# A change to a kernel

A Trainium2 kernel in raw Bass. Each change is traced through the code before it is run; then its result is given, and at the end why.

## The inputs

From the reference program:

~~~python
kernel_name = 'mk_prb_d1_jaxref_r4_476f96'
~~~

The reference program's inputs, by name, type and shape:

~~~text
L0_attn_u: float32 [1, 2048, 512]
L0_attn_in_proj_w: float32 [2320, 512]
L0_attn_conv_w: float32 [1280, 4]
L0_attn_conv_b: float32 [1280]
L0_attn_dt_bias: float32 [16]
L0_attn_A_log: float32 [16]
L0_attn_D_skip: float32 [16]
L0_attn_norm_w: float32 [1024]
L0_attn_out_proj_w: float32 [512, 1024]
L0_ffn_w_gate_router: float32 [8, 512]
L0_ffn_w_gate_proj: float32 [8, 192, 512]
L0_ffn_w_up_proj: float32 [8, 192, 512]
L0_ffn_w_down_proj: float32 [8, 512, 192]
~~~

## The kernel

This version passes the check below. Parts that the changes do not touch are left out, as marked.

~~~python
from contextlib import ExitStack
import concourse.bass as bass
from concourse import mybir
ALU = mybir.AluOpType
ACT = mybir.ActivationFunctionType
AX = mybir.AxisListType
F32 = mybir.dt.float32
F32R = mybir.dt.float32r
BF16 = mybir.dt.bfloat16
U32 = mybir.dt.uint32
I32 = mybir.dt.int32
P = 128
TOKENS, D = 2048, 512
KD = D // P
INNER, STATE, HEADS, HD, TAPS = 1024, 128, 16, 64, 4
XB = INNER // P
CB = XB + 2
E, F = 8, 192
FH = F // 2
T = TOKENS // P
G = T // 2
GT = 2 * P
C = HEADS + E
J = 2 * T + E - 1
# ... lines 25 to 29 left out
EPS = 1e-5
BIG = 1.0e30
class Area:
    def __init__(self, nc, start, end):
        self.nc, self.at, self.end = nc, start, end
    def __call__(self, name, shape, dt=F32):
        size = SIZES[dt]
        for n in shape[1:]:
            size *= n
        at, self.at = self.at, self.at + (size + 31) // 32 * 32
        assert self.at <= self.end, (name, self.at, self.end)
        return self.nc.alloc_sbuf_tensor_at(name, shape, dt, offset=at)
def block(nc, x, w_in, w_dtr, w_out, conv_w, conv_b, dt_bias, a_log, d_skip, norm_w,
          w_gu, w_down, ident_in, tri_in, stri_in, row_in, part_in, out):
    ctx = ExitStack()
    with ctx:
        def sem(name):
            return ctx.enter_context(nc.semaphore(name))
        def dram(name, shape):
            return nc.dram_tensor(name, shape, F32, kind="Internal").ap()
        xn_d = dram("xn_d", (TOKENS, D))
        xt_d = dram("xt_d", (G, P, KD, GT))
        cs_d = dram("cs_d", (T, HEADS, P))
        y_d = dram("y_d", (J * P, D))
        start = (nc.sbuf_base + 63) // 32 * 32
        top = nc.sbuf_usable_end // 32 * 32
        weights_size = E * (KD * 2 * F + 2 * D) * 2 * 4
        lasting = Area(nc, start, top)
        ident = lasting("ident", [P, P])
        tri = lasting("tri", [P, P])
        cs_tok = lasting("cs_tok", [P, T, HEADS])
        dt_tok = lasting("dt_tok", [P, T, HEADS])
        slot_u = lasting("slot_u", [P, 2, T], U32)
        prob = lasting("prob", [P, 2, T])
        idx = lasting("idx", [P, J], U32)
        eidx = lasting("eidx", [1, J], I32)
        packed = lasting("packed", [1, (J - 3) // 2], I32)
        wts = Area(nc, top - weights_size, top)
        guh = wts("guh", [P, E, KD, 2 * F], F32R)
        gul = wts("gul", [P, E, KD, 2 * F], F32R)
        dh = wts("dh", [FH, E, 2, D], F32R)
        dl = wts("dl", [FH, E, 2, D], F32R)
        gu_size, d_size = KD * 2 * F * 4, 2 * D * 4
        odd_stage = (Area(nc, top - weights_size + E * gu_size + (E - 1) * gu_size, top)("gur1", [P, KD, 2 * F]),
                     Area(nc, top - d_size, top)("dr1", [FH, 2, D]))
# ... lines 75 to 80 stand in the diff
                                w_gu, w_down, ident_in, tri_in, stri_in, row_in, part_in, xn_d, xt_d, cs_d,
# ... lines 82 to 95 stand in the diff
    body(0, 0, 0)
    with eng.Fori(0, (n - 1 - last) // 2) as i:
        body(i * 2 + 1, 1, i)
# ... lines 99 to 101 left out
class Chain:
    def __init__(self, eng, semaphore):
        self.eng, self.semaphore, self.n = eng, semaphore, 0
    def after(self):
        if self.n:
            self.eng.wait_ge(self.semaphore, self.n)
    def step(self, ins):
        ins.then_inc(self.semaphore, 1)
# ... lines 110 to 112 left out
def front(nc, area, sem, x, w_dtr_in, dt_bias, a_log, w_gu, w_down, ident_in, tri_in, stri_in, row_in, part_in,
          xn_d, xt_d, cs_d, ident, tri, cs_tok, dt_tok, slot_u, prob, idx, eidx, packed, guh, gul, dh, dl,
          odd_stage, front_done):
    with ExitStack() as ctx:
        sb = area
        def pb(name, shape):
            return ctx.enter_context(nc.psum_tensor(name, shape, F32))
# ... lines 120 to 133 left out
        over = Area(nc, area.at, area.end)
# ... lines 135 to 150 left out
        end = over("end", [P, E])
# ... lines 152 to 173 left out
        w_in = [sem(f"ew_in{i}") for i in range(2)]
        w_hi = sem("ew_hi")
        w_lo = sem("ew_lo")
# ... lines 177 to 209 left out
        def sync(sp):
            sp.dma_start(xin[0][:, :, :], xr[0]).then_inc(x_in[0], 16)
            sp.dma_start(ident[:, :], ident_in).then_inc(consts_in, 16)
            sp.dma_start(wr[:, :, :], w_dtr_in).then_inc(consts_in, 16)
            sp.dma_start(row[:, :], row_in.broadcast_to([P, ROW_N])).then_inc(consts_in, 16)
            sp.dma_start(bias_bc[:, :], dt_bias.broadcast_to([P, HEADS])).then_inc(consts_in, 16)
            sp.dma_start(alog_bc[:, :], a_log.broadcast_to([P, HEADS])).then_inc(consts_in, 16)
            sp.dma_start(tri[:, :], tri_in).then_inc(consts_in, 16)
            sp.dma_start(stri[:, :], stri_in).then_inc(consts_in, 16)
            sp.dma_start(part[:, :], part_in).then_inc(consts_in, 16)
            sp.dma_start(xin[1][:, :, :], xr[1]).then_inc(x_in[1], 16)
            def body(q, par):
                sp.wait_ge(xn_done, q + 1)
                sp.dma_start(xnr[q], xin[par][:, :, :]).then_inc(xn_out, 16)
                sp.wait_ge(xt_done, q * 2 + 2)
                sp.dma_start(xt_d[q], xt[par][:, :, :]).then_inc(xt_out[par], 16)
                if not static(q, NQ - 2, NQ - 1):
                    sp.wait_ge(xn_out, q * 16 + 16)
                    sp.dma_start(xin[par][:, :, :], xr[q + 2]).then_inc(x_in[par], 16)
            body(0, 0)
            body(1, 1)
            with sp.Fori(0, (NQ - 4) // 2) as i:
                body(i * 2 + 2, 0)
                body(i * 2 + 3, 1)
            body(NQ - 2, 0)
            body(NQ - 1, 1)
            for i in range(2):
                sp.wait_ge(xt_out[i], 16 * (NQ // 2) + i * 16)
            sp.wait_ge(xn_out, 16 * NQ)
            sp.sem_inc(rows_stored, 1)
            sp.wait_ge(ct_copied, 4)
            sp.dma_start(cs_d.rearrange("t h l -> h t l"), cst_rows[:, :, :]).then_inc(cs_out, 16)
            sp.wait_ge(cs_out, 16)
        def gpsimd(pool):
            pool.memset(nhalf[:, :], -0.5).then_inc(nh_done, 1)
            pool.wait_ge(nh_done, 1)
            for i in range(2):
                pool.dma_start(gur[i][:, :, :], w_gu[i]).then_inc(w_in[i], 16)
                pool.dma_start(dr[i][:, :, :], w_down[i]).then_inc(w_in[i], 16)
            def body(q, par, r):
                pool.wait_ge(mv_done, q + 1)
                pool.tensor_tensor(rstd[:, :], veps[:, :], nhalf[:, :], ALU.pow).then_inc(rstd_done, 1)
                if not static(q, 0, NQ - 1):
                    pool.wait_ge(w_lo, q * 2)
                    pool.dma_start(gur[1 - par][:, :, :], w_gu[q + 1]).then_inc(w_in[1 - par], 16)
                    pool.dma_start(dr[1 - par][:, :, :], w_down[q + 1]).then_inc(w_in[1 - par], 16)
            by_twos(pool, NQ, body)
        def scalar(act):
            act.wait_ge(consts_in, 16 * 8)
            act.activation(a_bc[:, :], alog_bc[:, :], ACT.Exp).then_inc(a_done, 1)
            def body(q, par, r):
                act.wait_ge(w_in[par], r * 32 + 32)
                act.copy(guh[:, bass.ds(q, 1), :, :].rearrange("p e k n -> p (e k) n"), gur[par][:, :, :]
                         ).then_inc(w_hi, 1)
                act.copy(dh[:, bass.ds(q, 1), :, :].rearrange("p e k n -> p (e k) n"), dr[par][:, :, :]
                         ).then_inc(w_hi, 1)
                if not static(q, 0):
                    act.wait_ge(r_done, q - 1 + CR)
                    act.wait_ge(xt_out[par], r * 16 + par * 16)
                for j in range(2):
                    act.wait_ge(tr_done, q * 2 + j + 1)
                    act.copy(xt[par][:, :, j * P:(j + 1) * P], pt[j][:, :, :]).then_inc(xt_done, 1)
            by_twos(act, NQ, body)
            act.wait_ge(b1, 1)
            act.activation(big[1][:, :, :], big[1][:, :, :], ACT.Exp).then_inc(e1, 1)
            act.wait_ge(b2, 1)
            act.activation(t1[2][:, :], t1[2][:, :], ACT.Exp).then_inc(e2, 1)
            act.wait_ge(cs_ready, 1)
            act.copy(cs_tok[:, :, :], pcs[:, :, :]).then_inc(cs_copied, 1)
            for k in range(4):
                act.wait_ge(ct_done, k + 1)
                act.copy(cst_rows[:, 4 * k:4 * k + 4, :], pct[:, :, :]).then_inc(ct_copied, 1)
        def vector(dve):
            dve.sem_inc(xt_out[1], 16)
            def statistics(q, par, r):
# ... lines 285 to 287 left out
                at = q * 6 + 2
                dve.wait_ge(st_chain, at)
                even, odd = stats[par][:, :, 1], stats[par][:, :, 4]
                dve.tensor_tensor(mv[:, :, 0], even, odd, ALU.add).then_inc(st_chain, 1)
                dve.tensor_tensor(mv[:, :, 1], even, odd, ALU.subtract).then_inc(st_chain, 1)
                dve.tensor_tensor(veps[:, :], stats[par][:, :, 2], stats[par][:, :, 5], ALU.add).then_inc(st_chain, 1)
                dve.wait_ge(st_chain, at + 3)
# ... lines 295 to 297 left out
                dve.tensor_scalar(veps[:, :], veps[:, :], 1.0 / D, EPS, ALU.mult, ALU.add).then_inc(st_chain, 1)
                dve.wait_ge(st_chain, at + 4)
                dve.tensor_tensor(veps[:, :], veps[:, :], mv[:, :, 1], ALU.add).then_inc(mv_done, 1)
# ... lines 301 to 305 left out
            def body(q, par, r):
                dve.wait_ge(rstd_done, q + 1)
                for j in range(2):
                    ins = dve.tensor_scalar(xin[par][:, j, :], xin[par][:, j, :], mv[:, j, 0:1], rstd[:, j:j + 1],
                                            ALU.subtract, ALU.mult)
                ins.then_inc(xn_done, 1)
# ... lines 312 to 314 left out
                dve.wait_ge(w_hi, q * 2 + 2)
                dve.tensor_tensor(gul[:, bass.ds(q, 1), :, :].rearrange("p e k n -> p (e k) n"), gur[par][:, :, :],
                                  guh[:, bass.ds(q, 1), :, :].rearrange("p e k n -> p (e k) n").bitcast(F32),
                                  ALU.subtract).then_inc(w_lo, 1)
                dve.tensor_tensor(dl[:, bass.ds(q, 1), :, :].rearrange("p e k n -> p (e k) n"), dr[par][:, :, :],
                                  dh[:, bass.ds(q, 1), :, :].rearrange("p e k n -> p (e k) n").bitcast(F32),
                                  ALU.subtract).then_inc(w_lo, 1)
# ... lines 322 to 327 left out
            dve.wait_ge(w_lo, 2 * E)
# ... lines 329 to 389 left out
            dve.tensor_tensor(m2[:, :], p2[:, :], m1[:, :], ALU.subtract).then_inc(b2, 1)
# ... lines 391 to 393 left out
            step, at = 1, 0
            for k in (9, 7, 5):
# ... lines 396 to 400 left out
                step, at = step * 2, 1 - at
# ... lines 402 to 405 left out
            dve.tensor_tensor(earlier[:, step + 1:, :], sums[at][:, step:T - 1, :], sums[at][:, 0:T - 1 - step, :],
                              ALU.add).then_inc(picks_done, 1)
# ... lines 408 to 464 left out
            low, high = slice(0, (J - 3) // 2), slice(1, (J - 1) // 2)
# ... lines 466 to 494 left out
        def tensor(pe):
            pe.wait_ge(consts_in, 16 * 8)
            pe.sem_inc(r_done, CR)
            def project(q, par):
# ... lines 499 to 508 left out
                pe.transpose(prt[:, 1, :], rt[:, P:2 * P], ident[0:C, 0:C]).then_inc(rtr_done, 1)
# ... lines 510 to 547 left out
def experts(nc, area, sem, w_in, win_stage, stage_in, xn_d, y_d, ident, idx, eidx, packed, guh, gul, dh, dl, front_done):
    with ExitStack() as ctx:
        sb = area
        def pb(name, shape):
            return ctx.enter_context(nc.psum_tensor(name, shape, F32))
# ... lines 553 to 568 left out
        xg_in = [sem(f"xg_in{i}") for i in range(2)]
# ... lines 570 to 581 left out
        y_out = [sem(f"y_out{i}") for i in range(2)]
        y_t = y_d.rearrange("(j p) d -> j p d", p=P)
        def sync(sp):
            sp.wait_ge(front_done, 1)
            def body(j, par, r):
                sp.wait_ge(y_done, j + 1 + CR)
                sp.dma_start(y_t[j], yo[par][:, :]).then_inc(y_out[par], 16)
                if static(j, 0):
# ... lines 590 to 597 stand in the diff
            pool.wait_ge(front_done, 1)
            def body(j, par, r):
                pool.wait_ge(xtr, j + CR - 1) if not static(j, 0) else None
                pool.tensor_copy(ic[par][:, :], idx[:, bass.ds(j, 1)]).then_inc(ic_done, 1)
                pool.wait_ge(ic_done, j + 1)
                pool.sem_inc(ic_ready, 1)
                pool.indirect_dma_start(xg[par][:, :], None, xn_d,
                                        bass.IndirectOffsetOnAxis(ap=ic[par][:, 0:1], axis=0)).then_inc(xg_in[par], 16)
            by_twos(pool, J, body, 2)
        def scalar(act):
            act.sem_inc(y_done, CR)
            def high(j, par):
                act.wait_ge(xtr, j + 1 + CR)
                act.copy(xgh[par][:, :, :], px[par][:, :, :]).then_inc(x_hi, 1)
            def result(j, par, r):
                act.wait_ge(down, j + 1 + CR)
                act.wait_ge(y_out[par], r * 16 + 16)
                act.copy(yo[par][:, :], pd[par][:, :]).then_inc(y_done, 1)
            def body(j, par, r):
                act.wait_ge(gu, j + 1)
                act.wait_ge(hg_done, j + CR)
                act.activation(th[:, :], pg[par][:, 0:F], ACT.Tanh, scale=0.5).then_inc(th_done, 1)
                if not static(j, J - 2, J - 1):
                    high(j + 2, par)
                if not static(j, 0):
                    result(j - 1, 1 - par, r - 1 + par)
                act.wait_ge(htr, j + 1)
                act.copy(hh[par][:, :, :], ph[par][:, :, :]).then_inc(h_hi, 1)
            high(0, 0)
            high(1, 1)
            by_twos(act, J, body, 2)
            result(J - 1, (J - 1) % 2, (J - 1) // 2)
        def vector(dve):
            dve.wait_ge(front.cs_out, 16)
            dve.sem_inc(front_done, 1)
            for s in (hg_done, x_lo):
                dve.sem_inc(s, CR)
            dve.sem_inc(h_lo, 2)
            dve.sem_inc(h_done, 2)
            for i in range(2):
                dve.sem_inc(y_out[i], 16)
            def low(j, par):
                dve.wait_ge(x_hi, j + 1)
                dve.tensor_tensor(xgl[par][:, :, :], px[par][:, :, :], xgh[par][:, :, :].bitcast(F32),
                                  ALU.subtract).then_inc(x_lo, 1)
            def body(j, par, r):
                dve.wait_ge(th_done, j + 1)
                dve.scalar_tensor_tensor(out=hg[:, :], in0=th[:, :], scalar=1.0, in1=pg[par][:, 0:F],
                                         op0=ALU.add, op1=ALU.mult).then_inc(hg_done, 1)
                dve.wait_ge(hg_done, j + 1 + CR)
                dve.wait_ge(htr, j) if not static(j, 0) else None
                dve.tensor_tensor(h[:, :], hg[:, :], pg[par][:, F:2 * F], ALU.mult).then_inc(h_done, 1)
                if not static(j, J - 2, J - 1):
                    low(j + 2, par)
                dve.wait_ge(h_hi, j + 1)
                dve.tensor_tensor(hl[par][:, :, :], ph[par][:, :, :], hh[par][:, :, :].bitcast(F32),
                                  ALU.subtract).then_inc(h_lo, 1)
            low(0, 0)
            low(1, 1)
            by_twos(dve, J, body, 2)
        def tensor(pe):
            pe.sem_inc(xtr, CR)
            pe.sem_inc(down, CR)
            pe.wait_ge(front_done, 1)
            def turn(j, par, r):
                pe.wait_ge(xg_in[par], r * 16 + 16)
# ... lines 664 to 695 left out
            def body(j, par, r):
# ... lines 697 to 702 left out
                elif par == 1:
                    both[:] = [pe.value_load(packed[0:1, bass.ds(r, 1)], min_val=0, max_val=E ** 4 - 1)]
                    before, following = both[0] & (E - 1), (both[0] >> 6) & (E - 1)
                else:
                    before, following = (both[0] >> 3) & (E - 1), (both[0] >> 9) & (E - 1)
# ... lines 708 to 714 left out
            both = []
            first = expert_of(0)
            turn(0, 0, 0)
            turn(1, 1, 0)
# ... lines 719 to 726 stand in the diff
    NP = len(PAIRS)
    assert NP == NX + NZ
    TAKEN = ((0, 1, 2, 3), (4, 5, 6, 7, 8))
    with ExitStack() as ctx:
# ... lines 731 to 739 stand in the diff
        y = over("y", [P, XB, P])
        ysq = over("ysq", [P, XB, P])
        xl1 = over("xl1", [P, KD, GT], F32R)
        wh = sb("wh", [P, KD, (CB + XB) * P], F32R)
        wl = sb("wl", [P, KD, (CB + XB) * P], F32R)
        wo = sb("wo", [P, XB, D])
        conv_w = sb("conv_w", [P, CB, TAPS])
        conv_b = sb("conv_b", [P, CB])
        d_skip = sb("d_skip", [P, XB])
        norm_w = sb("norm_w", [P, XB])
        ones = sb("ones", [P, 1])
# ... lines 751 to 758 stand in the diff
        e2 = sb("e2", [P, XB, P])
        cst = [sb(f"cst{i}", [P, HEADS]) for i in range(2)]
        dec = [sb(f"dec{i}", [P, HEADS]) for i in range(2)]
# ... lines 762 to 764 left out
        carry = sb("carry", [P, XB, 2, HD])
        var = sb("var", [P, 1])
        rstd = sb("rstdy", [P, 1])
        res = sb("res", [P, D])
        ya = [sb(f"ya{i}", [P, D]) for i in range(2)]
        pwt = sb("pwt", [P, 2])
        sidx = sb("sidx", [P, 2], U32)
        o = sb("o", [P, D])
        pi = [pb(f"pi{i}", [P, 2, GT]) for i in range(2)]
        pxb = [pb(f"pxb{i}", [P, 4, P]) for i in range(2)]
# ... lines 775 to 783 stand in the diff
        xg_in = [sem(f"xt_in{i}") for i in range(2)]
        xh_done = sem("xh_done")
        xl_done = sem("xl_done")
# ... lines 787 to 829 left out
        ss = sem("ss")
        var_done = sem("var_done")
        rstd_done = sem("rstd_done_m")
# ... lines 833 to 847 stand in the diff
            sp.dma_start(norm_w[:, :], norm_w_in).then_inc(c_in, 16)
            def load_x(g, par):
                sp.dma_start(xl[par][:, :, :].bitcast(F32), xt_d[g]).then_inc(xg_in[par], 16)
            def load_decays(t, c):
                sp.dma_start(m[c][:, :, :], cs_d[t].unsqueeze(0).broadcast_to([P, HEADS, P])).then_inc(bc_in[c], 16)
            def load_decays2(t):
                for half in range(2):
                    sp.dma_start(e2[half * HD:(half + 1) * HD, :, :],
                                 cs_d[t][half * XB:(half + 1) * XB, :].unsqueeze(0).broadcast_to([HD, XB, P])
                                 ).then_inc(e2_in, 16)
# ... lines 858 to 866 stand in the diff
                for c in range(2):
                    t = g * 2 + c
                    if not static(t, T - 1):
                        sp.wait_ge(ydiag, t * 2 + CR)
                        load_decays(t + 1, 1 - c)
                    if c == 0 and not static(g, G - 2, G - 1):
                        sp.wait_ge(in_full, g * NP + NP + CR)
                        load_x(g + 2, par)
                    elif c == 0 and static(g, G - 2):
                        sp.wait_ge(in_full, g * NP + NP + CR)
                        sp.sem_inc(xg_in[par], 16)
# ... lines 878 to 885 left out
                body(i * 2 + 2, 0)
                body(i * 2 + 3, 1)
            body(G - 2, 0)
# ... lines 889 to 901 stand in the diff
                pool.wait_ge(tree, t * 3 + 4)
                pool.tensor_tensor(ysq[:, 0:2, :], ysq[:, 0:2, :], ysq[:, 2:4, :], ALU.add).then_inc(tree, 1)
                pool.wait_ge(tree, t * 3 + 5)
                pool.tensor_tensor(ysq[:, 0:1, :], ysq[:, 0:1, :], ysq[:, 1:2, :], ALU.add).then_inc(tree, 1)
            def factor(t):
                pool.wait_ge(var_done, t + 1 + CR)
                pool.wait_ge(o_done, t + CR)
                pool.tensor_tensor(rstd[:, :], var[:, :], nhalf[:, :], ALU.pow).then_inc(rstd_done, 1)
            def body(g, par):
                for c in range(2):
# ... lines 912 to 916 left out
                    pool.tensor_tensor(xdd[:, :, :, :], xdt[:, :, :, :],
                                       dec[c][:, :].rearrange("p (a b) -> p b a", a=2).unsqueeze(3)
                                       .broadcast_to([P, XB, 2, HD]), ALU.mult).then_inc(xdd_done, 1)
# ... lines 920 to 926 left out
                    pool.sem_inc(sidx_ready, 1)
# ... lines 928 to 934 left out
                    pool.tensor_tensor(carry[:, :, :, :], carry[:, :, :, :],
                                       cd[c][:, :].rearrange("p (a b) -> p b a", a=2).unsqueeze(3)
                                       .broadcast_to([P, XB, 2, HD]), ALU.mult).then_inc(cdec, 1)
                    pool.wait_ge(yd, t * 2 + 2 + CR)
                    pool.wait_ge(ye, t * 2 + 2 + CR)
                    pool.tensor_tensor(y[:, :, :], y[:, :, :], e2[:, :, :], ALU.add).then_inc(yadd, 1)
# ... lines 941 to 947 left out
        def stage_act(act, g, n, par):
            convolved, i = PAIRS[n]
            act.wait_ge(in_full, g * NP + n + 1 + CR)
            if convolved:
                if i == 0:
                    act.wait_ge(ctap, g * (3 * CB) + CR)
                    act.copy(raw[:, :, 0:HALO], raw[:, :, GT:GT + HALO]).then_inc(halo, 1)
                    act.wait_ge(halo, g + 1)
                act.copy(raw[:, 2 * i:2 * i + 2, HALO:HALO + GT], pi[n % 2][:, :, :]).then_inc(inx_free, 1)
                act.wait_ge(inx_free, g * NX + i + 1 + CR)
                for b in (2 * i, 2 * i + 1):
                    act.activation(xs[par][:, b, :], raw[:, b, 0:GT], ACT.Identity, bias=conv_b[:, b:b + 1],
                                   scale=conv_w[:, b, 0:1]).then_inc(tap, 1)
# ... lines 961 to 963 left out
            convolved, i = PAIRS[n - 1]
            if n and convolved:
                act.wait_ge(ctap, g * (3 * CB) + 6 * i + 6 + CR)
# ... lines 967 to 969 left out
        def stage_dve(dve, g, n, par):
            convolved, i = PAIRS[n]
            if convolved:
                for k in range(1, TAPS):
                    for b in (2 * i, 2 * i + 1):
                        if k == 1:
                            dve.wait_ge(tap, g * CB + b + 1)
                        else:
                            dve.wait_ge(ctap, g * (3 * CB) + 6 * i + 2 * (k - 1) + (b - 2 * i) - 1 + CR)
                        dve.scalar_tensor_tensor(out=xs[par][:, b, :], in0=raw[:, b, k:k + GT],
                                                 scalar=conv_w[:, b, k:k + 1], in1=xs[par][:, b, :],
                                                 op0=ALU.mult, op1=ALU.add).then_inc(ctap, 1)
            else:
                dve.wait_ge(tz_done, g * NZ + i + 1)
                zz = zs[par][:, 2 * i:2 * i + 2, :]
                dve.scalar_tensor_tensor(out=zz, in0=zz, scalar=1.0, in1=pi[n % 2][:, :, :],
                                         op0=ALU.add, op1=ALU.mult).then_inc(inz_free, 1)
            convolved, i = PAIRS[n - 1]
# ... lines 988 to 992 left out
        def split_act(act, g, par, r):
            act.wait_ge(xg_in[par], r * 16 + 16)
            act.copy(xh[par][:, :, :], xl[par][:, :, :].bitcast(F32)).then_inc(xh_done, 1)
        def split_dve(dve, g, par):
            dve.wait_ge(xh_done, g + 1)
            dve.tensor_tensor(xl[par][:, :, :], xl[par][:, :, :].bitcast(F32), xh[par][:, :, :].bitcast(F32),
                              ALU.subtract).then_inc(xl_done, 1)
        def stage_pe(pe, g, n, par):
            convolved, i = PAIRS[n]
            if n == 0:
                pe.wait_ge(xl_done, g + 1)
            if n >= 2:
                conv2, i2 = PAIRS[n - 2]
# ... lines 1006 to 1008 left out
            for h in range(2):
                at = (2 * i + h + (0 if convolved else CB)) * P
                k3 = 0
                for ww, xx in ((wh, xh[par]), (wl, xh[par]), (wh, xl[par])):
                    for k in range(KD):
# ... lines 1014 to 1028 stand in the diff
                    act.wait_ge(cdec, t - 1 + CR)
                act.activation(dec[c][:, :], dec[c][:, :], ACT.Exp)
                act.activation(cd[c][:, :], m[c][:, :, P - 1], ACT.Exp).then_inc(dec_done, 1)
                act.wait_ge(dec_done, t + 1 + CR)
            def kernel_part(t, c, part, parts):
                for h in range(HEADS * part // parts, HEADS * (part + 1) // parts):
                    act.activation(m[c][:, h, :], m[c][:, h, :], ACT.Relu, bias=cst[c][:, h:h + 1],
                                   scale=-1.0).then_inc(seg, 1)
                if part == parts - 1:
                    act.wait_ge(seg, t * HEADS + HEADS)
                    act.activation(m[c][:, :, :], m[c][:, :, :], ACT.Exp, scale=-1.0).then_inc(me, 1)
            def square(t):
                act.wait_ge(ygate, t + 1 + CR)
                act.wait_ge(ss, t + CR)
# ... lines 1043 to 1053 stand in the diff
                    taken = TAKEN[c] if not static(g, G - 1) else ()
                    more = not static(t, T - 1)
                    act.wait_ge(btr, t + 1)
                    act.wait_ge(st, t + CR)
                    act.copy(btok[:, :], pk[:, 0, :]).then_inc(btok_done, 1)
# ... lines 1059 to 1062 left out
                    if more:
                        decay_factors(t + 1, 1 - c)
                        kernel_part(t + 1, 1 - c, 0, 4)
# ... lines 1066 to 1069 left out
                    if more:
                        kernel_part(t + 1, 1 - c, 1, 4)
                        kernel_part(t + 1, 1 - c, 2, 4)
                    for n in taken[2:3]:
                        stage_act(act, g + 1, n, 1 - par)
                    if more:
                        kernel_part(t + 1, 1 - c, 3, 4)
                    if c == 1 and taken:
                        split_act(act, g + 2, par, r + 1)
                    for n in taken[3:]:
# ... lines 1080 to 1099 stand in the diff
                if not static(t, 0):
                    dve.wait_ge(me, t - 1 + CR)
                    dve.wait_ge(xdd_done, t - 1 + CR)
                dve.tensor_copy(cst[c][:, :], cs_tok[:, bass.ds(t, 1), :].rearrange("p t h -> p (t h)")
                                ).then_inc(cst_done, 1)
                dve.wait_ge(cst_done, t + 1)
# ... lines 1106 to 1118 stand in the diff
                    tok = slice(c * P, (c + 1) * P)
                    first = static(t, 0)
                    taken = TAKEN[c] if not static(g, G - 1) else ()
                    def decayed(half):
                        blocks = slice(4 * half, 4 * half + 4)
# ... lines 1124 to 1126 left out
                    def own(half):
# ... lines 1128 to 1131 left out
                        for b in range(4 * half, 4 * half + 4):
                            ins = dve.scalar_tensor_tensor(
                                out=y[:, b, :], in0=xs[par][:, b, tok], scalar=d_skip[:, b:b + 1],
                                in1=py[1][:, b - 4 * half, :], op0=ALU.mult, op1=ALU.add)
                        ins.then_inc(yd, 1)
# ... lines 1137 to 1146 left out
                    dve.tensor_tensor(cbm[:, :], pk[:, 1, :], tri[:, :], ALU.mult).then_inc(cbm_done, 1)
                    dve.wait_ge(me, t + 1 + CR)
                    dve.wait_ge(cbm_done, t + 1 + CR)
                    dve.tensor_tensor(m[c][:, :, :], m[c][:, :, :],
                                      cbm[:, :].unsqueeze(1).broadcast_to([P, HEADS, P]), ALU.mult).then_inc(m_done, 1)
# ... lines 1152 to 1170 left out
                    for half in range(2):
                        dve.wait_ge(st, t + 1 + CR)
                        sl = carry[:, 4 * half:4 * half + 4, :, :].rearrange("p b a d -> p (b a d)")
                        dve.tensor_tensor(sl, pxb[half][:, :, :].rearrange("p b l -> p (b l)"), sl,
                                          ALU.add).then_inc(cadd, 1)
# ... lines 1176 to 1179 left out
            def residual(t):
                if not static(t, 0):
                    dve.wait_ge(res_done, t + CR)
                dve.tensor_copy(pwt[:, :], prob[:, :, bass.ds(t, 1)].rearrange("p k t -> p (k t)")
# ... lines 1184 to 1187 left out
                dve.scalar_tensor_tensor(out=res[:, :], in0=ya[0][:, :], scalar=pwt[:, 0:1], in1=res[:, :],
                                         op0=ALU.mult, op1=ALU.add).then_inc(ra_done, 1)
                dve.wait_ge(ra_done, t + 1)
                dve.wait_ge(ya_in[1], t * 16 + 16)
                dve.scalar_tensor_tensor(out=res[:, :], in0=ya[1][:, :], scalar=pwt[:, 1:2], in1=res[:, :],
# ... lines 1193 to 1199 stand in the diff
                dve.wait_ge(res_done, t + 1 + CR)
                dve.wait_ge(o_out, t * 16 + 16)
                dve.scalar_tensor_tensor(out=o[:, :], in0=po[:, :], scalar=rstd[:, 0:1], in1=res[:, :],
                                         op0=ALU.mult, op1=ALU.add).then_inc(o_done, 1)
            groups(dve, body)
# ... lines 1205 to 1218 stand in the diff
                for b in range(XB):
                    mm = pe.matmul(po[:, :], y[:, b, :], wo[:, b, :], start=b == 0, stop=b == XB - 1)
                mm.then_inc(op, 1)
# ... lines 1222 to 1224 left out
                pe.matmul(pk[:, 2, 0:1], ysq[:, 0, :], ones[:, :], start=True, stop=True).then_inc(ss, 1)
            def body(g, par):
                for c in range(2):
                    t = g * 2 + c
                    tok = slice(c * P, (c + 1) * P)
                    taken = TAKEN[c] if not static(g, G - 1) else ()
                    def stage(n):
                        for k in taken[n:n + 1]:
                            stage_pe(pe, g + 1, k, 1 - par)
                    def off(half):
                        pe.wait_ge(ye, t * 2 + half + CR)
                        for b in range(4):
                            cols = carry[:, 4 * half + b, :, :].rearrange("p a d -> p (a d)")
                            mm = pe.matmul(py[0][:, b, :], cols, xs[par][:, XB + 1, tok], start=True, stop=True)
# ... lines 1239 to 1247 left out
                    if not static(t, 0, 1):
                        pe.wait_ge(var_done, t - 1 + CR)
                    pe.wait_ge(cbm_done, t + CR)
                    pe.transpose(pk[:, 0, :], xs[par][:, XB, tok], ident[:, :]).then_inc(btr, 1)
                    pe.wait_ge(cadd, t * 2 + CR)
                    for half in range(2):
                        for b in range(4):
                            tr = pe.transpose(pxb[half][:, b, :], xs[par][:, 4 * half + b, tok], ident[:, :])
                        tr.then_inc(xtr, 1)
                    stage(0)
                    pe.wait_ge(btok_done, t + 1 + CR)
                    pe.matmul(pk[:, 1, :], xs[par][:, XB, tok], xs[par][:, XB + 1, tok], start=True,
                              stop=True).then_inc(cbt, 1)
                    stage(1)
# ... lines 1262 to 1264 left out
                    stage(2)
# ... lines 1266 to 1273 left out
                    mm.then_inc(st, 1)
                    diag(1)
                    stage(3)
# ... lines 1277 to 1282 stand in the diff
    from concourse.bass_utils import run_bass_kernel_spmd as run
    a = {k: np.ascontiguousarray(v) for k, v in inputs.items()}
    w = a["L0_attn_in_proj_w"]
    zw, xw, dtw = w[:INNER], w[INNER:INNER + CB * P], w[INNER + CB * P:]
    def by_half(v):
        return v.reshape(XB, 2, -1).transpose(1, 0, 2).reshape(v.shape)
# ... lines 1289 to 1298 left out
    arrays = {
        "x": a["L0_attn_u"].reshape(TOKENS, D),
        "w_in": rows(np.concatenate([xw, zw]).T, KD),
        "w_dtr": rows(np.concatenate([by_half(dtw), a["L0_ffn_w_gate_router"]]).T, KD),
        "w_out": rows(a["L0_attn_out_proj_w"].T, XB),
# ... lines 1304 to 1324 left out
~~~

## The check

Each version is built for the chip and then run in the instruction-level simulator with its race detector on. The run must end, and the outputs must be finite and agree with the reference within bounds. A version can fail by a data race, a semaphore race, a deadlock, NaN or inf, wrong values, a read of memory that it has not written, or a refusal by the build. The simulator fills memory that was never written with NaN and refuses most reads of bytes that still belong to an earlier tile.

## Change 1, to the kernel above

~~~diff
--- before.py
+++ after.py
@@ -75,6 +75,7 @@
         win_stage = Area(nc, lasting.at, top)("win_stage", [P, KD - 1, (CB + XB) * P])
         slice_size = (CB + XB) * P * 4
         stage_in = sem("stage_in")
+        ended = {name: sem(f"ended_{name}") for name in ("gpsimd", "scalar", "vector", "tensor")}
         front_done = sem("front_done")
         with nc.Block() as engines:
             front_parts = front(nc, Area(nc, lasting.at, top - weights_size), sem, x, w_dtr, dt_bias, a_log,
@@ -82,14 +83,18 @@
                                 ident, tri, cs_tok, dt_tok, slot_u, prob, idx, eidx, packed, guh, gul, dh, dl, odd_stage, front_done)
             expert_parts = experts(nc, Area(nc, lasting.at + PRE * slice_size, top - weights_size), sem, w_in, win_stage, stage_in,
                                    xn_d, y_d, ident, idx, eidx, packed, guh, gul, dh, dl, front_done)
+            mamba_parts = mamba(nc, Area(nc, lasting.at, top), lasting.at, stage_in, ended, experts.y_out, sem, x,
+                                w_in, w_out, conv_w, conv_b, d_skip, norm_w, xt_d, cs_d, y_d, ident, tri, cs_tok,
+                                dt_tok, slot_u, prob, out)
             for name in ("sync", "gpsimd", "scalar", "vector", "tensor"):
-                def both(eng, name=name):
+                def stages(eng, name=name):
                     front_parts[name](eng)
                     expert_parts[name](eng)
+                    if name != "sync":
+                        eng.sem_inc(ended[name], 1)
+                    mamba_parts[name](eng)
                 {"sync": engines.sync, "gpsimd": engines.gpsimd, "scalar": engines.scalar,
-                 "vector": engines.vector, "tensor": engines.tensor}[name](both)
-        mamba(nc, Area(nc, lasting.at + (KD - 1) * slice_size, top), lasting.at, win_stage, stage_in, sem, x, w_in, w_out, conv_w, conv_b, d_skip,
-              norm_w, xt_d, cs_d, y_d, ident, tri, cs_tok, dt_tok, slot_u, prob, out)
+                 "vector": engines.vector, "tensor": engines.tensor}[name](stages)
 PRE = 2
 CR = 1
 def by_twos(eng, n, body, last=1):
@@ -590,8 +595,6 @@
                     for k in range(PRE):
                         sp.dma_start(win_stage[:, k, :], w_in[:, k, :]).then_inc(stage_in, 16)
             by_twos(sp, J, body, 2)
-            for i in range(2):
-                sp.wait_ge(y_out[i], 16 * ((J + 1 - i) // 2) + 16)
         def gpsimd(pool):
             pool.wait_ge(front.rows_stored, 1)
             pool.wait_ge(front.idx_done, 1)
@@ -719,8 +722,9 @@
             gate_up(0, 0, first)
             by_twos(pe, J, body, 2)
             down_product(J - 1, (J - 1) % 2, expert_of(J - 1))
+        experts.y_out = y_out
         return {"sync": sync, "gpsimd": gpsimd, "scalar": scalar, "vector": vector, "tensor": tensor}
-def mamba(nc, area, stage_at, win_stage, stage_in, sem, x, w_in, w_out_in, conv_w_in, conv_b_in, d_skip_in, norm_w_in,
+def mamba(nc, area, stage_at, stage_in, ended, y_out, sem, x, w_in, w_out_in, conv_w_in, conv_b_in, d_skip_in, norm_w_in,
           xt_d, cs_d, y_d, ident, tri, cs_tok, dt_tok, slot_u, prob, out):
     NX, NZ = CB // 2, XB // 2
     PAIRS = ((True, 0), (True, 1), (True, 2), (False, 0), (True, 3), (True, 4), (False, 1), (False, 2), (False, 3))
@@ -731,9 +735,12 @@
         sb = area
         def pb(name, shape):
             return ctx.enter_context(nc.psum_tensor(name, shape, F32))
-        wlast = sb("wlast", [P, (CB + XB) * P])
-        wraw = [win_stage[:, k, :] for k in range(KD - 1)] + [wlast[:, :]]
-        over = Area(nc, stage_at, sb.at)
+        stage = Area(nc, stage_at, sb.end)
+        wraw = stage("wraw", [P, KD, (CB + XB) * P])
+        HALO = TAPS - 1
+        raw = stage("raw", [P, CB, HALO + GT])
+        sb.at = stage.at
+        over = Area(nc, stage_at, stage_at + (CB + XB) * P * KD * 4)
         m = [over(f"m{i}", [P, HEADS, P]) for i in range(2)]
         xdt = over("xdt", [P, XB, 2, HD])
         xdd = over("xdd", [P, XB, 2, HD])
@@ -751,8 +758,6 @@
         nhalf = sb("nhalf1", [P, 1])
         xh = [sb(f"xh{i}", [P, KD, GT], F32R) for i in range(2)]
         xl = [sb("xl0", [P, KD, GT], F32R), xl1]
-        HALO = TAPS - 1
-        raw = sb("raw", [P, CB, HALO + GT])
         xs = [sb(f"xs{i}", [P, CB, GT]) for i in range(2)]
         zs = [sb(f"zs{i}", [P, XB, GT]) for i in range(2)]
         tx = [sb(f"tx{i}", [P, 2, GT]) for i in range(2)]
@@ -775,9 +780,10 @@
         py = [pb(f"py{i}", [P, 4, P]) for i in range(2)]
         pk = pb("pk", [P, 4, P])
         po = pb("po", [P, D])
-        w_in_s = [sem(f"w_in_s{k}") for k in range(PRE, KD)]
+        w_in_s = [sem(f"w_in_s{k}") for k in range(2)]
         w_hi = sem("w_hi")
-        w_lo = sem("w_lo")
+        w_lo = [sem("w_lo0"), sem("w_lo1")]
+        wo_done = sem("wo_done")
         c_in = sem("c_in")
         prep = sem("prep")
         nh_done = sem("nh_done_m")
@@ -833,15 +839,26 @@
         res_done = sem("res_done")
         o_done = sem("o_done")
         o_out = sem("o_out")
-        block = ctx.enter_context(nc.Block())
+        FIRST = 6 * P
         out_t = out.rearrange("(t p) d -> t p d", p=P)
         x_t = x.rearrange("(t p) d -> t p d", p=P)
+        OWN = 2
+        def columns(n):
+            convolved, i = PAIRS[n]
+            at = (2 * i + (0 if convolved else CB)) * P
+            return slice(at, at + 2 * P)
+        def split_weights(eng, n, done):
+            eng.wait_ge(w_hi, n + 1)
+            eng.tensor_tensor(wl[:, :, columns(n)], wraw[:, :, columns(n)], wh[:, :, columns(n)].bitcast(F32),
+                              ALU.subtract).then_inc(done, 1)
         def groups(eng, body):
             by_twos(eng, G, lambda g, par, r: body(g, par))
-        @block.sync
-        def _(sp):
-            for k in range(PRE, KD):
-                sp.dma_start(wraw[k], w_in[:, k, :]).then_inc(w_in_s[k - PRE], 16)
+        def sync(sp):
+            for name in ("tensor", "scalar", "vector", "gpsimd"):
+                sp.wait_ge(ended[name], 1)
+            sp.dma_start(xl[0][:, :, :].bitcast(F32), xt_d[0]).then_inc(xg_in[0], 16)
+            for n, cols in enumerate((slice(0, FIRST), slice(FIRST, (CB + XB) * P))):
+                sp.dma_start(wraw[:, PRE:, cols], w_in[:, PRE:, cols]).then_inc(w_in_s[n], 16)
             sp.dma_start(conv_w[:, :, :], conv_w_in).then_inc(c_in, 16)
             sp.dma_start(conv_b[:, :], conv_b_in).then_inc(c_in, 16)
             sp.dma_start(d_skip[:, :], d_skip_in).then_inc(c_in, 16)
@@ -858,9 +875,9 @@
             def store(t):
                 sp.wait_ge(o_done, t + 1 + CR)
                 sp.dma_start(out_t[t], o[:, :]).then_inc(o_out, 16)
-            load_x(0, 0)
             sp.dma_start(wo[:, :, :], w_out_in).then_inc(c_in, 16)
-            sp.wait_ge(w_lo, KD)
+            sp.wait_ge(w_lo[0], OWN)
+            sp.wait_ge(w_lo[1], NP - OWN)
             load_decays(0, 0)
             load_x(1, 1)
             def body(g, par):
@@ -889,13 +906,21 @@
             body(G - 1, 1)
             store(T - 1)
             sp.wait_ge(o_out, 16 * T + 16)
-        @block.gpsimd
-        def _(pool):
+        def gpsimd(pool):
             for s in (yadd, ygate, xdd_done, cdec, rstd_done):
                 pool.sem_inc(s, CR)
             pool.sem_inc(tree, 3)
             pool.memset(nhalf[:, :], -0.5).then_inc(nh_done, 1)
             pool.wait_ge(nh_done, 1)
+            for name in ("tensor", "scalar", "vector"):
+                pool.wait_ge(ended[name], 1)
+            for n in range(OWN, NP):
+                split_weights(pool, n, w_lo[1])
+            pool.wait_ge(c_in, 80)
+            pool.tensor_tensor(wo[:, :, :], wo[:, :, :], norm_w[:, :].unsqueeze(2).broadcast_to([P, XB, D]),
+                               ALU.mult).then_inc(wo_done, 1)
+            for i in range(2):
+                pool.wait_ge(y_out[i], 16 * ((J + 1 - i) // 2) + 16)
             def sums(t):
                 pool.wait_ge(ysqd, t + 1 + CR)
                 pool.tensor_tensor(ysq[:, 0:4, :], ysq[:, 0:4, :], ysq[:, 4:8, :], ALU.add).then_inc(tree, 1)
@@ -1014,15 +1039,19 @@
                         mm = pe.matmul(pi[n % 2][:, h, :], ww[:, k, at:at + P], xx[:, k, :], start=k3 == 0, stop=k3 == 11)
                         k3 += 1
             mm.then_inc(in_full, 1)
-        @block.scalar
-        def _(act):
+        def scalar(act):
             for s in (inx_free, btok_done, dec_done, me, e2_done, ysqd):
                 act.sem_inc(s, CR)
-            for k in range(KD):
-                act.wait_ge(stage_in, 16 * PRE) if k < PRE else act.wait_ge(w_in_s[k - PRE], 16)
-                act.copy(wh[:, k, :], wraw[k]).then_inc(w_hi, 1)
+            for name in ("tensor", "vector", "gpsimd"):
+                act.wait_ge(ended[name], 1)
+            act.wait_ge(stage_in, 16 * PRE)
+            def high(n):
+                act.wait_ge(w_in_s[0 if columns(n).stop <= FIRST else 1], 16)
+                act.copy(wh[:, :, columns(n)], wraw[:, :, columns(n)]).then_inc(w_hi, 1)
             split_act(act, 0, 0, 0)
-            act.wait_ge(prep, 4)
+            for n in range(3):
+                high(n)
+            act.wait_ge(prep, 5)
             def decay_factors(t, c):
                 act.wait_ge(dsub, t + 1)
                 if not static(t, 0):
@@ -1043,11 +1072,15 @@
                 act.activation(ysq[:, :, :], y[:, :, :], ACT.Square).then_inc(ysqd, 1)
             for n in range(NP):
                 stage_act(act, 0, n, 0)
-                if n == 3:
+                if n + 3 < NP:
+                    high(n + 3)
+                if n == 6:
+                    decay_factors(0, 0)
+                if n == 7:
+                    kernel_part(0, 0, 0, 2)
                     split_act(act, 1, 1, 0)
-                    decay_factors(0, 0)
-                if n > 3:
-                    kernel_part(0, 0, n - 4, NP - 4)
+                if n == 8:
+                    kernel_part(0, 0, 1, 2)
             def body(g, par, r):
                 for c in range(2):
                     t = g * 2 + c
@@ -1080,20 +1113,22 @@
                         stage_act(act, g + 1, n, 1 - par)
             by_twos(act, G, body)
             square(T - 1)
-        @block.vector
-        def _(dve):
+        def vector(dve):
             for s in (inz_free, xs_done, xdt_done, cbm_done, m_done, ye, yd, cadd, var_done, o_done, ctap, res_done):
                 dve.sem_inc(s, CR)
             dve.sem_inc(o_out, 16)
+            for name in ("tensor", "scalar", "gpsimd"):
+                dve.wait_ge(ended[name], 1)
+            split_dve(dve, 0, 0)
+            for n in range(OWN):
+                split_weights(dve, n, w_lo[0])
             dve.memset(ones[:, :], 1.0).then_inc(prep, 1)
             dve.memset(carry[:, :, :, :], 0.0).then_inc(prep, 1)
-            for k in range(KD):
-                dve.wait_ge(w_hi, k + 1)
-                dve.tensor_tensor(wl[:, k, :], wraw[k], wh[:, k, :].bitcast(F32), ALU.subtract).then_inc(w_lo, 1)
-            split_dve(dve, 0, 0)
+            for i in range(2):
+                dve.wait_ge(y_out[i], 16 * ((J + 1 - i) // 2) + 16)
             dve.memset(raw[:, :, GT:GT + HALO], 0.0).then_inc(prep, 1)
             dve.wait_ge(c_in, 80)
-            dve.tensor_scalar(conv_w[:, :, :], conv_w[:, :, :], 0.5, None, ALU.mult)
+            dve.tensor_scalar(conv_w[:, :, :], conv_w[:, :, :], 0.5, None, ALU.mult).then_inc(prep, 1)
             dve.tensor_scalar(conv_b[:, :], conv_b[:, :], 0.5, None, ALU.mult).then_inc(prep, 1)
             def decay_differences(t, g, c):
                 dve.wait_ge(bc_in[c], g * 16 + 16)
@@ -1106,13 +1141,9 @@
                 dve.tensor_tensor(dec[c][:, :], m[c][:, :, P - 1], cst[c][:, :], ALU.subtract).then_inc(dsub, 1)
             for n in range(NP):
                 stage_dve(dve, 0, n, 0)
-                if n == 1:
+                if n == 6:
                     decay_differences(0, 0, 0)
-                if n == 4:
-                    split_dve(dve, 1, 1)
-            for b in range(XB):
-                ins = dve.tensor_scalar(wo[:, b, :], wo[:, b, :], norm_w[:, b:b + 1], 0.5, ALU.mult, ALU.mult)
-            ins.then_inc(prep, 1)
+            split_dve(dve, 1, 1)
             def body(g, par):
                 for c in range(2):
                     t = g * 2 + c
@@ -1193,7 +1224,7 @@
                                          op0=ALU.mult, op1=ALU.add).then_inc(res_done, 1)
             def variance(t):
                 dve.wait_ge(ss, t + 1 + CR)
-                dve.tensor_scalar(var[:, :], pk[:, 2, 0:1], 0.25 / INNER, EPS, ALU.mult, ALU.add).then_inc(var_done, 1)
+                dve.tensor_scalar(var[:, :], pk[:, 2, 0:1], 1.0 / INNER, 4 * EPS, ALU.mult, ALU.add).then_inc(var_done, 1)
             def finish(t):
                 dve.wait_ge(rstd_done, t + 1 + CR)
                 dve.wait_ge(op, t + 1 + CR)
@@ -1205,14 +1236,16 @@
             residual(T - 1)
             variance(T - 1)
             finish(T - 1)
-        @block.tensor
-        def _(pe):
+        def tensor(pe):
             for s in (in_full, st, yoff, ydiag, op, ss):
                 pe.sem_inc(s, CR)
-            pe.wait_ge(w_lo, KD)
+            for name in ("scalar", "vector"):
+                pe.wait_ge(ended[name], 1)
             for n in range(NP):
+                pe.wait_ge(w_lo[0], n + 1) if n < OWN else pe.wait_ge(w_lo[1], n + 1 - OWN)
                 stage_pe(pe, 0, n, 0)
             pe.wait_ge(prep, 5)
+            pe.wait_ge(wo_done, 1)
             def project(t):
                 pe.wait_ge(ygate, t + 1 + CR)
                 pe.wait_ge(o_done, t + CR)
@@ -1277,6 +1310,7 @@
                     stage(4)
             groups(pe, body)
             project(T - 1)
+        return {"sync": sync, "gpsimd": gpsimd, "scalar": scalar, "vector": vector, "tensor": tensor}
 def kernel(**inputs):
     import numpy as np
     import concourse.bacc as bacc
~~~

### Trace

1. The hunks in order.
 - Setup: adds four `ended` semaphores.
 - Block: `mamba` becomes part of the single `nc.Block()`. Each engine except sync runs front, experts, `sem_inc(ended[name], 1)`, then mamba.
 - Experts sync: removes its `y_out` waits; exports `experts.y_out`.
 - Mamba layout: `wraw` becomes one tensor of four slices, with `raw` directly behind it; `over` covers `wraw`.
 - Semaphores: `w_in_s` is split by columns, `w_lo` becomes two, `wo_done` is new.
 - Sync: `ended` waits, the `xl[0]` load first, then column-wise `wraw` loads.
 - Pool: `nhalf` memset, `ended` waits, weight splits 2..8, the `wo` scaling, `y_out` waits.
 - Scalar: `high(n)` per pair, new places for decay work.
 - Vector: splits 0 and 1, `y_out` waits, `prep` of five increments, variance constants.
 - Tensor: per-pair `w_lo` waits, `wo_done`.

2. Space in `over`. One slice is 18*128*4 = 9216 bytes, so four are 36864. `m` takes 2*8192 = 16384; `xdt`, `xdd`, `y`, `ysq`, `xl1` take 4096 each, 20480 in all. The sum is 36864, equal to the limit, and `assert self.at <= self.end` holds. `raw` is moved, not added, so total use does not grow.

3. Arithmetic. Before, `wo` carried 0.5 and the variance was 0.25*s/INNER + EPS. Now `wo` lacks 0.5 and the variance is s/INNER + 4*EPS. Since 0.5*(0.25a + e)^-0.5 = (a + 4e)^-0.5, the product is unchanged.

4. Counts. `c_in` gets conv_w, conv_b, d_skip, norm_w and wo: 5*16 = 80, as both waits ask. `prep` gets ones, carry, raw, conv_w, conv_b: 5, as scalar and tensor ask. `w_lo[0]` reaches 2 and `w_lo[1]` reaches 7 = NP - OWN.

5. Does the opening deadlock? Scalar does `high(0..2)`; vector splits 0 and 1, pool splits 2; the PE runs stages 0 to 2. `stage_act(0)` needs `in_full` and `prep` 5, which needs DMAs, vector work and the copies that scalar issues before its own `prep` wait. Then `high(3)` follows stage 0, up to `high(8)` after n == 5. Scalar therefore issues `high(8)` before it reaches `decay_factors` at n == 6, so pool's split 8 can complete, sync passes `w_lo[1]` and loads decays, and `decay_differences` at n == 6 on vector is fed. No cycle appears.

6. Do the columns match the DMAs? Pairs 0, 1, 2 end at 256, 512, 768 = FIRST, so they need `w_in_s[0]`; the rest wait on `w_in_s[1]`. Slices 0 and 1 are covered by `stage_in` 32. This closes.

7. `sem_inc(ended[...])` is not attached to an engine instruction. The Trainium skill (PSUM page) says a sequencer increment can fire while the engine's prior instruction is in flight. Is expert work really over when sync passes? Sync's last experts body waited `y_done` for j = J - 1, attached to scalar's last `yo` copy, which waited `down` from the PE's last product. Sync then loads `xl[0]`; `split_act` waits `xg_in[0]`, `split_dve` waits `xh_done`, and the weight splits wait `w_hi`. So those chains are ordered behind completed expert work. The last `yo` stores are covered by the later `y_out` waits; the addresses of `yo` are in lines left out, so that part stays undecided.

8. Which mamba instructions stand before any such wait? Scalar, vector and tensor start with `sem_inc` and waits. Pool does not: `pool.memset(nhalf[:, :], -0.5).then_inc(nh_done, 1)` comes first, and only after `wait_ge(nh_done, 1)` come the `ended` waits. Formerly mamba followed the earlier block. Where are the bytes of `nhalf`?

9. Address of `nhalf` from `lasting.at`: `wraw` 36864; `raw` 10*259*4 = 10360, padded to 10368, gives 47232; `wh` 84096; `wl` 120960; `wo` 137344; `conv_w` 160 gives 137504; `conv_b` 64 gives 137568; `d_skip` 137600; `norm_w` 137632; `ones` 137664. So `nhalf` starts at 137664. The lasting area is 512+512+1024+1024+128+128+160+160+96 = 3744, and `start` is about base + 32. `nhalf` is near base + 141440.

10. Address of the expert weights: `weights_size` = 8*(1536+1024)*8 = 163840, ending at `top`. The Trainium skill (SBUF page) gives about 208 KiB usable, 212992 bytes, so the weights begin near base + 49152. `guh` takes 8*6144 = 49152 and `gul` the next 49152: base + 98304 to base + 147456. `nhalf` at base + 141440 lies inside `gul`, offset 43136; 43136 - 7*6144 = 128. That is `gul[:, 7, 0, 32]`, a live low part of expert 7's gate weight. The exact end of usable memory is approximate, so expert 7 could become the end of expert 6, but the buffer is `gul` within a wide margin.

11. Could the PE be done with `gul` when pool gets there? Pool's last body, j = 38, waits `xtr` >= 38; with CR = 1 that means 37 turns, j = 0..36. It copies the index column, waits `ic_done`, and issues the gather for tile 38. Nothing makes it wait for the gather or for the PE. The PE must wait `xg_in[par]` for that gather before turn 38, and the gate-and-up product of tile 38 comes after that. So pool reaches the memset while at least that product, reading `guh` and `gul`, is still to come.

12. Does another line order them? Pool's `ended["tensor"]` wait comes after the memset. The PE waits on pool only through the gather DMA, issued before the memset, so `nh_done` tells the PE nothing. There is no edge in either direction between `memset(nhalf)` and the PE's late reads of `gul`. The experts of the last tiles are run-time values; `end` and `packed` indicate tiles laid out in expert order, so late tiles fall on the highest experts, expert 7 first. The lines that build `eidx` are left out, so this last point is likely rather than printed.

13. Effect if the write lands first: one column of `gul` for expert 7 becomes -0.5 on all partitions. That low part should be a tiny rounding remainder, so any real token tile on expert 7 computed afterwards would also be wrong. Padding tiles would hide the values but not the unordered access.

14. PSUM reuse: mamba's `pi` is written after `w_lo[0]`, behind the chain of step 7, so scalar's last `pd` read and vector's last `ph` read are finished. `load_decays` and `load_x(1, 1)` into `over` wait for all nine splits of `wraw`. These close.

15. Weighing. Counts, algebra, layout and the opening order hold. The fault met first is pool's early memset of `nhalf` over `gul` while the PE still has tiles to multiply; a race detector sees two accesses to the same SBUF bytes that nothing orders. Wrong values from the same write rank second, and the unseen place of `yo` third. The forecast is a data race.

Verdict before the run: it fails with a data race (chance of passing: 12 in 100).

### Result

The version read memory that it had not written, or went out of bounds.

~~~text
RuntimeError: Attempt to read data for sbuf tensor gul_59 (id: 16) accessed memory that's potentially conflicting with
  - nhalf1_162 (line 41, 
~~~

## Why change 1 failed

Another version passed the same check. Against the failing version (the hunks that bear on the fault; 4 others are left out):

~~~diff
--- before.py
+++ after.py
@@ -910,10 +909,10 @@
             for s in (yadd, ygate, xdd_done, cdec, rstd_done):
                 pool.sem_inc(s, CR)
             pool.sem_inc(tree, 3)
+            for name in ("tensor", "scalar", "vector"):
+                pool.wait_ge(ended[name], 1)
             pool.memset(nhalf[:, :], -0.5).then_inc(nh_done, 1)
             pool.wait_ge(nh_done, 1)
-            for name in ("tensor", "scalar", "vector"):
-                pool.wait_ge(ended[name], 1)
             for n in range(OWN, NP):
                 split_weights(pool, n, w_lo[1])
             pool.wait_ge(c_in, 80)
~~~

The pool queue of mamba opens with `pool.memset(nhalf[:, :], -0.5).then_inc(nh_done, 1)`; its `ended` waits come after. Pool reaches it early. In its last experts body, j = 38, it waits for `xtr` 38, which with CR = 1 means 37 turns (j = 0 to 36), then issues the gather for tile 38. The PE must still turn that tile and multiply it by `guh` and `gul`.

By the printed sizes and the usable end taken in step 10, `nhalf1` lies about 141440 bytes above the base and `gul` about 98304 to 147456. The message confirms the overlap: a read of `gul_59` met bytes that it calls potentially conflicting with `nhalf1_162`, and the printed code writes that tensor only in this memset. The deciding rule is the check's: the simulator refuses most reads of bytes that still belong to another tile.

In the kernel before the change mamba had its own later `nc.Block()`, and the check found no fault in these lines. The repair moves the `ended` waits above the memset, and this is a cure. Before `ended["scalar"]`, scalar waits `down` for the last tile, so the PE's weight reads are over.

A chip could be harmed too (not run): engines synchronize only through semaphores, as the Trainium skill's architecture page says, and none orders this pair. A `gul` column could become -0.5. Which expert was read is not named.

The trace in hindsight. Steps 8 to 12 reached the real pair; the false step is 15: "a race detector sees two accesses to the same SBUF bytes that nothing orders". It assumed that the race detector reports first. The stated check also refuses most reads of bytes held by another tile. Step 11 had shown pool free to write well before the PE's last read, so the write under `nhalf1` and then a read under `gul` was the likely order, and that gives the refusal.

Step 6 closed too soon. "Slices 0 and 1 are covered by `stage_in` 32" checks time, not the name. Those slices are written through `win_stage[:, k, :]` and read through `stage("wraw", ...)`, a separate tensor at the same address, where the kernel before the change used views of `win_stage`. The same check would likely refuse that read later (not run), and whether a hunk left out of the repair mends it is not shown; its bytes agree.

The sums of steps 9 to 11 recount correctly. The wrong values of step 13 come from the same unordered write, so the passing version lacks them; `yo` stays undecided.

To carry over. When separate blocks are merged into one queue per engine, check the first write of the later stage against every buffer it overlays, and ask which engine may still read that buffer. If the write can land before that read, the simulator's ownership refusal can come ahead of a race report, as it did here.
